# A change to a kernel

A Trainium2 kernel in raw Bass. Each change is traced through the code before it is run; then its result is given, and at the end why.

## The inputs

From the reference program:

~~~python
kernel_name = 'mk_macaron_d1_jaxref_r8_9536fc'
_drawn_inputs = setup_inputs
def setup_inputs(seed: int=0):
    np.random.seed(seed)
    _w = jnp.asarray
    def _L0_attn_setup():
        import jax, jax.numpy as jnp
        import numpy as np
        B, T, D, S = (8, 512, 256, 128)
        def _layernorm(x, gamma, beta, eps=1e-05):
            mu = jnp.mean(x, axis=-1, keepdims=True)
            var = jnp.var(x, axis=-1, keepdims=True)
            return (x - mu) * jax.lax.rsqrt(var + eps) * gamma + beta
        key = jax.random.key(seed)
        ks = jax.random.split(key, 9)
        sd = 0.02
        return {'x': jax.random.normal(ks[0], (B, T, D), dtype=jnp.float32), 'gamma': jnp.ones((D,), dtype=jnp.float32), 'beta': jnp.zeros((D,), dtype=jnp.float32), 'W_in': jax.random.normal(ks[1], (D, 3 * S), dtype=jnp.float32) * sd, 'b_in': jnp.zeros((3 * S,), dtype=jnp.float32), 'W_out': jax.random.normal(ks[2], (S, D), dtype=jnp.float32) * sd, 'b_out': jnp.zeros((D,), dtype=jnp.float32), 'W_skip': jax.random.normal(ks[3], (D, D), dtype=jnp.float32) * sd, 'b_skip': jnp.zeros((D,), dtype=jnp.float32)}
    _L0_attn_in = _L0_attn_setup()
    def _L0_ffn_setup():
        import jax, jax.numpy as jnp
        import numpy as np
        import math
        N_EMBD = 256
        N_HEAD = 16
        HEAD_DIM = N_EMBD // N_HEAD
        B, T = (2, 256)
        key = jax.random.key(seed)
        k1, k2, k3 = jax.random.split(key, 3)
        x = jax.random.normal(k1, (B, T, N_EMBD), dtype=jnp.float32)
        W_gate = jax.random.normal(k2, (N_HEAD, N_EMBD), dtype=jnp.float32) * 0.02
        W_qkv = jax.random.normal(k3, (3 * N_EMBD, N_EMBD), dtype=jnp.float32) * 0.02
        return {'x': x, 'W_gate': W_gate, 'W_qkv': W_qkv}
    _L0_ffn_in = _L0_ffn_setup()
    _d = {'L0_attn_x': _L0_attn_in['x'], 'L0_attn_gamma': _L0_attn_in['gamma'], 'L0_attn_beta': _L0_attn_in['beta'], 'L0_attn_W_in': _L0_attn_in['W_in'], 'L0_attn_b_in': _L0_attn_in['b_in'], 'L0_attn_W_out': _L0_attn_in['W_out'], 'L0_attn_b_out': _L0_attn_in['b_out'], 'L0_attn_W_skip': _L0_attn_in['W_skip'], 'L0_attn_b_skip': _L0_attn_in['b_skip'], 'L0_ffn_W_gate': _L0_ffn_in['W_gate'], 'L0_ffn_W_qkv': _L0_ffn_in['W_qkv']}
    _x0 = _d['L0_attn_x']
    _d['L0_attn_x'] = jax.random.normal(jax.random.fold_in(jax.random.key(seed), 1), (1, 2048, 256), dtype=_x0.dtype)
    del _x0
    return _d
def setup_inputs(seed=0):
    import zlib
    import numpy as np
    out = dict(_drawn_inputs(seed))
    spreads = {'L0_attn_gamma': (1.0, 0.6),
     'L0_attn_beta': (0.0, 0.8),
     'L0_attn_b_in': (0.0, 0.8),
     'L0_attn_b_out': (0.0, 0.1),
     'L0_attn_b_skip': (0.0, 0.1)}
    factors = {'L0_attn_W_in': 3.771,
     'L0_attn_W_out': 3.696,
     'L0_ffn_W_gate': 4.967,
     'L0_ffn_W_qkv': 4.142}
    for name, (base, spread) in spreads.items():
        noise = np.random.default_rng([zlib.crc32(name.encode()), seed]).standard_normal(out[name].shape)
        drawn = base * np.exp(spread * noise) if base else spread * noise
        out[name] = jnp.asarray(drawn.astype(out[name].dtype))
    for name, factor in factors.items():
        out[name] = (out[name] * factor).astype(out[name].dtype)
    return out
~~~

## The kernel

This version passes the check below. Parts that the changes do not touch are left out, as marked.

~~~python
import concourse.bass as bass
from concourse import mybir
from contextlib import ExitStack
T = 2048
D = 256
H = 16
HD = D // H
S = 128
P = 128
EPS = 1e-5
NT = T // P
QW = 512
NCH = T // QW
TC = QW // P
GH = 4
NG = H // GH
DC = D // P
VW = 32
# ... lines 19 to 25 stand in the diff
HALF = P // 2
Q_PART = (0, 0, 1)
# ... lines 28 to 34 stand in the diff
def key_tiles(c):
    return TC * (c + 1)
def key_tile(c, j):
    return (TC * c + j, j) if j < TC else (j - TC, 0)
UNITS = [(0, c, g) for c in range(NCH) for g in range(NG)] \
    + [(1, c, g) for c in (1, 2, 3, 0) for g in range(NG)]
# ... lines 41 to 75 stand in the diff
PER_STEP = 2
FIRST_WORK = [("wgate",), ("stats", 0, 0), ("norm", 0, 0), ("squares",)] + [("weights", r) for r in range(6)] \
    + [("turn", 0, 0, 0), ("range", 0), ("turn", 0, 0, 1), ("range", 1), ("gate", 0, 0)] \
    + prepare(0, 0)[5:]
SIDE_WORK = [(-4, -4, prepare(0, 1)), (18, 18, [("bias",)]), (18, 25, prepare(0, 2)), (57, 57, prepare(0, 3)),
             (57, 68, branch(0)), (81, 81, prepare(1, 0)), (118, 140, branch(1)), (140, 142, prepare(1, 1)),
# ... lines 82 to 88 stand in the diff
    "stats": (0, [("DVE", 2500)]), "norm": (0, [("ACT", 2350)]), "turn": (480, [("ACT", 480)]),
    "gate": (1850, [("DVE", 450), ("ACT", 250)]), "pick": (0, [("DVE", 1400)]),
    "kv": (1800, [("DVE", 600)]), "choose": (0, [("DVE", 950)]), "q": (1800, [("ACT", 560), ("DVE", 660)]),
# ... lines 92 to 102 stand in the diff
AHEAD, LOSS = 8, (("PE", 0.5), ("DVE", 1.0), ("ACT", 0.5))
WARM_SPARE, WARM_WORK = 200, 217
# ... lines 105 to 108 left out
def weights(e, past):
    if e[0] == "qk":
        return 0.44 * width(e[1]), "rows", [("ACT", EXP + EXP_COLUMN * width(e[1]) * 2)]
    if e[0] == "pv":
        return 1.75 * width(e[1]), "columns", []
# ... lines 114 to 120 stand in the diff
    return pe, "full", then
def unit_no(l, c, g):
    return UNITS.index((l, c, g))
def needs(e):
    k = e[0]
    if k in ("norm", "turn", "gate", "pick", "q", "qout", "kv", "choose", "kpack", "keys"):
        l, c = e[1:3]
# ... lines 128 to 133 stand in the diff
        return [("gates", e[1], 1) if k == "scan" else ("scan", e[1])]
    if k == "add":
        return [("rec", e[1], 1), ("skip", e[1], 1)]
    return [("squares",) if e[1] == 0 else ("range", 0)] if k == "range" else []
# ... lines 138 to 144 stand in the diff
        self.stretch, self.streamed, self.full = 0.0, 0.0, True
        self.done = dict(PE=0.0, ACT=0.0, DVE=0.0, POOL=0.0)
# ... lines 147 to 153 left out
        self.at, self.done, self.halves = dict(at), dict(done), list(halves)
        self.free = list(free)
# ... lines 156 to 178 left out
    def start(self, e):
# ... lines 180 to 184 left out
        return max([t] + self.halves) if weights(e, None)[0] else t
# ... lines 186 to 192 stand in the diff
        if e[0] == "qk":
# ... lines 194 to 216 left out
        if e[0] in ("max", "row"):
            l, c, g = UNITS[e[1]]
# ... lines 219 to 231 stand in the diff
        free = [b <= t for b in self.free]
# ... lines 233 to 237 left out
        late, _, b = min(found)
# ... lines 239 to 241 left out
    def place(self, e):
        at, ended = self.at, self.ended
# ... lines 244 to 247 left out
        elif e[0] in RINGED or (e[0] == "warm" and e[3]):
# ... lines 249 to 270 left out
        reach = TO_READER if pe else 0
# ... lines 272 to 286 stand in the diff
            self.free[self.bank["sums", e[1]]] = t + TO_PE
        if e[0] in RINGED:
            self.free[self.bank[e]] = t + TO_PE
        ended[e] = t
# ... lines 291 to 294 left out
def weave():
# ... lines 296 to 307 left out
    scores = [("qk", s, hp) for s in range(len(STEPS)) for hp in range(2)]
    sums, maxima, ends, rows = [], [], [], []
    for u, (l, c, g) in enumerate(UNITS):
        sums += [("pv", s) for s in range(FIRST[u], LAST[u] + 1)] + [("oev", u)]
        ends.append(("fin", u))
        if l == 1 and g == NG - 1:
# ... lines 314 to 321 stand in the diff
    due = [s for s, _ in SIDE]
    at = [0] * len(lists)
    def candidates():
# ... lines 325 to 328 left out
        for k, work in enumerate(lists):
# ... lines 330 to 333 left out
            if t is None:
# ... lines 335 to 341 stand in the diff
            elif k == 0:
                rank = clock.at["ACT"] - now
# ... lines 344 to 365 left out
        for _ in range(AHEAD):
# ... lines 367 to 375 left out
        fill = filler(found)
# ... lines 377 to 386 left out
ORDER, BANK = weave()
NO, FILL_NO, KIND_COUNT = {}, {}, {}
for _e in ORDER:
    NO[_e] = KIND_COUNT.get(_e[0], 0)
    KIND_COUNT[_e[0]] = NO[_e] + 1
# ... lines 392 to 399 stand in the diff
        _count[read_by_scalar(_e)] += 1
        FREED[_e] = _count[read_by_scalar(_e)]
HELD, _holder = {}, {}
for _e in ORDER:
    _to = ("sums", STEPS[_e[1]][0]) if _e[0] == "pv" and STEPS[_e[1]][1] == 0 else _e
    if _to in BANK:
        _banks = BANK[_to] if _e[0] == "qk" else [BANK[_to]]
# ... lines 407 to 416 stand in the diff
def filled(e):
    return FILL_NO[e] + 1
def prep_no(l, c):
    return NO["keys", l, c]
def macaron_block(nc, x, gamma, beta, w_in, b_in, w_out, b_out, w_skip, b_skip, w_gate, w_qkv, out):
    f32, f16 = mybir.dt.float32, mybir.dt.float16
    ALU, ACT, AX = mybir.AluOpType, mybir.ActivationFunctionType, mybir.AxisListType.X
    q_scratch = nc.dram_tensor("q_scratch", (2 * NCH, 2, DC, P, QW), f16, kind="Internal").ap()
    ctx = ExitStack()
    with ctx:
        def sb(name, shape, dt=f32):
            return ctx.enter_context(nc.sbuf_tensor(name, shape, dt))
        def pb(name, shape, dt=f32):
            return ctx.enter_context(nc.psum_tensor(name, shape, dt))
        def sem(name):
            return ctx.enter_context(nc.semaphore(name))
# ... lines 433 to 463 left out
        k_in = sb("k_in", [P, TC, HD])
# ... lines 465 to 471 stand in the diff
        r2 = sb("r2", [P, TC])
        rstd = sb("rstd", [P, TC])
        shift = sb("shift", [P, TC])
        s1 = sb("s1", [P, TC])
# ... lines 476 to 487 left out
        kv = sb("kv", [P, TC, 2 * HD])
        k_rows = sb("k_rows", [P, TC, P], f16)
        k_tl = sb("k_tl", [P, 2, NCH, QW], f16)
# ... lines 491 to 501 stand in the diff
        y_att = sb("y_att", [P, GH * TC, HD])
# ... lines 503 to 511 left out
        def bank_of(e):
            return ps[:, BANK[e], :]
# ... lines 514 to 527 left out
        s_fill = sem("s_fill")
        s_rd = sem("s_rd")
        s_ra = sem("s_ra")
# ... lines 531 to 536 left out
        s_rc = sem("s_rc")
# ... lines 538 to 557 stand in the diff
        s_h = sem("s_h")
# ... lines 559 to 565 left out
        def q_rows(rows, c, g, hh, first, n):
            col = ((g % 2) * 2 + hh // 2) * QW + first
# ... lines 568 to 576 stand in the diff
        def _(sp):
            sp.dma_start(bands(0), x[0, 0:QW, :].rearrange("(t p) d -> p t d", p=P)).then_inc(s_xld[0], 16)
# ... lines 579 to 629 left out
        def _(pool):
            g_ = nc.gpsimd
            n_own = [0]
            def own(ins):
                n_own[0] += 1
                ins.then_inc(s_pch, 1)
                pool.wait_ge(s_pch, n_own[0])
# ... lines 637 to 641 left out
            g_.affine_select(out=ident[:, :], in_=ident[:, :], compare_op=ALU.not_equal, fill=1.0,
                             base=0, pattern=[[-1, P]], channel_multiplier=1).then_inc(s_ident, 1)
            def stats_of(e):
                _, l, c = e
                k = NO[e]
# ... lines 647 to 663 stand in the diff
                pool.wait_ge(s_norms, 2)
                g_.tensor_tensor(w_root[:, :], w_ratio[:, :], w_exps[:, :], op=ALU.pow).then_inc(s_root, 1)
            def constants():
# ... lines 667 to 669 left out
                g_.tensor_copy(ident_h[:, :], ident[:, :])
                own(g_.memset(k_rows[:, :, :], 0.0))
# ... lines 672 to 677 stand in the diff
            def attention(e):
                if e[0] == "qk":
                    _, s, k = e
                    v, j = STEPS[s]
                    if j < TC:
                        pool.wait_ge(s_exp, exp_no(s, k))
                        pr = probs[:, s % NB, 2 * k:2 * k + 2, P * j:P * j + P]
                        g_.affine_select(out=pr, in_=pr, compare_op=ALU.is_ge, fill=0.0, base=0,
                                         pattern=[[0, 2], [1, P]], channel_multiplier=-1).then_inc(s_msk, 1)
                elif e[0] == "fin":
                    l, c, g = UNITS[e[1]]
                    pool.wait_ge(s_rd, FREED[e])
# ... lines 690 to 702 stand in the diff
                parts = k_rows[:, :, :].rearrange("p t (g d) -> p t g d", d=HD)
                if n == 0:
                    pool.wait_ge(s_rd, FREED["range", 1])
# ... lines 706 to 711 stand in the diff
                    pool.wait_ge(s_wcol, 48)
                    pool.wait_ge(s_wrow, 32)
                    g_.tensor_tensor(b_sum[:, :], b_out_r[:, :], b_skip_r[:, :], op=ALU.add)
                    pool.wait_ge(s_rd, FREED[e])
# ... lines 716 to 719 left out
                    last.then_inc(s_bias, 1)
# ... lines 721 to 738 left out
                elif kind == "add":
                    c = e[1]
                    pool.wait_ge(s_rd, FREED["rec", c, 1])
                    pool.wait_ge(s_ra, FREED["skip", c, 1])
                    g_.tensor_tensor(bands(c), bands(c), sk[:, :, :], op=ALU.add).then_inc(s_x2, 1)
            for e in ORDER:
                if e[0] in ("qk", "fin"):
                    attention(e)
                elif e[0] == "stats":
                    stats_of(e)
# ... lines 749 to 758 stand in the diff
        @block.scalar
        def _(act):
            a_ = nc.scalar
            act.dma_start(wqkv_n[:, :, :], w_qkv.rearrange("(r p) d -> p r d", p=P)).then_inc(s_wqkv, 16)
            act.dma_start(wg_n[:, :], w_gate).then_inc(s_wqkv, 16)
            def norm(e):
                k = NO[e]
                act.wait_ge(s_std, k + 1)
# ... lines 767 to 773 left out
            def evict(e):
                bank = bank_of(e)
                act.wait_ge(s_fill, filled(e))
                if e[0] == "wgate":
                    a_.activation(wg_t[:, :, :], bank[:, 0:DC * H].rearrange("p (a h) -> p a h", a=DC), ACT.Copy)\
                        .then_inc(s_ra, 1)
                elif e[0] == "turn":
                    dst = u2t if e[1] == 2 else ut
                    a_.activation(dst[:, e[3], :], bank[:, :], ACT.Copy).then_inc(s_ra, 1)
# ... lines 783 to 788 stand in the diff
                        act.wait_ge(s_md[v % 2], 32 * (v // 2))
                    a_.activation(m_row[:, v % 2, :], as_rows(bank), ACT.Copy).then_inc(s_ra, 1)
            def preparation(e):
                kind, l, c = e[0], e[1], e[2]
                n = prep_no(l, c)
                if kind == "gate":
                    act.wait_ge(s_rd, FREED[e])
                    a_.activation(ge[:, :, :], gd[:, :, :], ACT.Exp).then_inc(s_ge, 1)
                elif kind == "q":
# ... lines 798 to 801 left out
                    else:
                        act.wait_ge(s_rd, FREED["range", 1])
                    a_.activation(q_part[:, 0, b, :], bank_of(e)[:, :], ACT.Copy, scale=w_mul[:, 0:1])\
                        .then_inc(s_q1, 1)
                elif kind == "kpack":
                    act.wait_ge(s_kv, n + 1)
# ... lines 808 to 818 stand in the diff
                act.wait_ge(s_fill, filled(e))
                if kind == "gates" and b == 0:
# ... lines 821 to 824 left out
                    a_.activation(th[:, :], bank[:, :], ACT.Tanh, bias=b_half[:, 0:1], scale=0.5).then_inc(s_ra, 1)
                elif kind == "gates" and b == 2:
                    if c:
# ... lines 828 to 833 stand in the diff
                        last = a_.activation(sk[:, 2 * b + t, :], bank[:, t * D:(t + 1) * D], ACT.Copy,
                                             scale=s1[:, 2 * b + t:2 * b + t + 1])
# ... lines 836 to 846 stand in the diff
                    i = key_tile(UNITS[v][1], j)[1]
# ... lines 848 to 851 left out
                    banks = scores_of(s, k)
# ... lines 853 to 855 left out
                    last.then_inc(s_exp, 1)
                elif e[0] == "oev":
                    v = e[1]
                    act.wait_ge(s_pv, LAST[v] + 1)
                    if v:
# ... lines 861 to 874 stand in the diff
        def _(dve):
            v_ = nc.vector
            n_own = [0]
            def own(ins):
                n_own[0] += 1
                ins.then_inc(s_dch, 1)
                dve.wait_ge(s_dch, n_own[0])
            def stats_of(e):
# ... lines 883 to 890 left out
                for t in range(TC):
                    last = v_.bn_stats(stats[:, t, :], x_sb[:, TC * c + t, :])
# ... lines 893 to 902 stand in the diff
                dve.wait_ge(s_fill, filled(e))
                v_.tensor_copy(wqkv_t[:, :, r * P:(r + 1) * P],
                               bank_of(e)[:, 0:DC * P].rearrange("p (a h) -> p a h", a=DC)).then_inc(s_rd, 1)
            def squares():
                rows = wqkv_n[:, 0:2 * DC, :]
# ... lines 908 to 932 left out
            def preparation(e):
# ... lines 934 to 978 left out
                elif kind == "q":
                    b = e[3]
                    dve.wait_ge(s_q1, NO[e] + 1)
                    v_.scalar_tensor_tensor(q_part[:, 1, b, :], bank_of(e)[:, :], w_mul[:, 0:1], q_part[:, 0, b, :],
                                            ALU.mult, ALU.subtract).then_inc(s_rd, 1)
            mx2_p = mx2[:, :].rearrange("p (o a x) -> p o a x", o=2, a=2)
            mxf_p = mxf[:, :].rearrange("p (o x) -> p o x", o=2)
# ... lines 986 to 1011 stand in the diff
                    dve.wait_ge(s_c2, v + 1)
                    v_.scalar_tensor_tensor(mx2_p[:, :, 1, :], mxf_p, 1.0 / M_SCALE, mx2_p[:, :, 0, :],
                                            ALU.mult, ALU.subtract).then_inc(s_mx, 1)
                    dve.wait_ge(s_mx, v + 1)
            def finish(e):
                v = e[1]
                o = bank_of(e)[:, :].rearrange("p (g x) -> p g x", x=VW)
                dve.wait_ge(s_fill, filled(e))
# ... lines 1020 to 1026 left out
            def recurrence(e):
# ... lines 1028 to 1047 left out
                elif kind == "rec":
                    _, c, i = e
                    dve.wait_ge(s_fill, filled(e))
                    dve.wait_ge(s_xb, c + 1)
# ... lines 1052 to 1058 stand in the diff
                elif e[0] == "stats":
                    stats_of(e)
# ... lines 1061 to 1071 left out
        def _(pe):
# ... lines 1073 to 1108 left out
            def ranges(e):
# ... lines 1110 to 1114 left out
                else:
                    pe.wait_ge(s_rd, FREED["range", 0])
                    mm(bank[:, 0:2], ones[:, :], w_diag[:, :], start=True, stop=True).then_inc(s_fill, 1)
            def turn(e):
                _, l, c, dc = e
                pe.wait_ge(s_ln, NO["norm", l, c] + 1)
                bank_free(e)
                bank = bank_of(e)
                for t in range(TC):
# ... lines 1124 to 1130 stand in the diff
                    pe.wait_ge(s_ra, max(FREED["turn", l, c, 1], FREED["wgate",]))
                    if kind != "gate" and prep_no(l, c) == 0:
                        pe.wait_ge(s_rd, FREED["weights", 5])
# ... lines 1134 to 1138 left out
                elif kind == "kv":
                    t = e[3]
                    for dc in range(DC):
                        last = mm(bank[:, :], ut[:, dc, t * P:(t + 1) * P], wqkv_t[:, dc, D:3 * D],
                                  start=dc == 0, stop=dc == DC - 1)
                elif kind == "q":
                    b = e[3]
                    for dc in range(DC):
# ... lines 1147 to 1153 stand in the diff
                last.then_inc(s_fill, 1)
            def recurrence(e):
                kind = e[0]
# ... lines 1157 to 1187 left out
            def maxima(e):
# ... lines 1189 to 1192 left out
                if e[0] == "row":
                    pe.wait_ge(s_mx, v + 1)
                    tr(as_rows(bank), mx2[:, :], ident_h[:, :]).then_inc(s_fill, 1)
                    return
# ... lines 1197 to 1206 stand in the diff
                    bank_free(e)
                    bank = bank_of(e)
                    pe.wait_ge(s_oe, e[1] + 1)
                    for i in range(TC):
                        last = tr(bank[:, i * P:(i + 1) * P], o_sb[:, i * P:(i + 1) * P], ident[:, :])
                    last.then_inc(s_fill, 1)
# ... lines 1213 to 1238 left out
            for e in ORDER:
# ... lines 1240 to 1247 left out
                elif e[0] == "warm":
# ... lines 1249 to 1255 stand in the diff
_INS = ['L0_attn_x', 'L0_attn_gamma', 'L0_attn_beta', 'L0_attn_W_in', 'L0_attn_b_in', 'L0_attn_W_out',
        'L0_attn_b_out', 'L0_attn_W_skip', 'L0_attn_b_skip', 'L0_ffn_W_gate', 'L0_ffn_W_qkv']
_OUTS = [((1, T, D), 'float32')]
def kernel(**inputs):
# ... lines 1260 to 1265 left out
    for name in _INS:
        a = _np.ascontiguousarray(inputs[name])
        arrays[f"in_{name}_dram"] = a
        args.append(nc.dram_tensor(f"in_{name}_dram", a.shape, _mybir.dt.from_np(a.dtype), kind="ExternalInput").ap())
    for i, (shape, dtype) in enumerate(_OUTS):
        dt = _mybir.dt.from_np(_np.dtype(dtype))
        args.append(nc.dram_tensor(f"out_{i}_dram", shape, dt, kind="ExternalOutput").ap())
# ... lines 1273 to 1276 left out
~~~

## The check

Each version is built for the chip and then run in the instruction-level simulator with its race detector on. The run must end, and the outputs must be finite and agree with the reference within bounds. A version can fail by a data race, a semaphore race, a deadlock, NaN or inf, wrong values, a read of memory that it has not written, or a refusal by the build. The simulator fills memory that was never written with NaN and refuses most reads of bytes that still belong to an earlier tile.

## Change 1, to the kernel above

~~~diff
--- before.py
+++ after.py
@@ -19,7 +19,7 @@
 NBANK = 8
 NB = 4
 LAG = 3
-DIAG_BUFS = 4
+RELU_BUFS = 6
 WARM_UP = 5
 SCALE = 1.0 / HD ** 0.5
 LOWEST = -3e38
@@ -28,7 +28,7 @@
 K_PART = (0, 1, 0)
 KX = HD * len(Q_PART)
 M_SCALE = 32768.0
-IN_RANGE, LIFT = 40000.0, 0.125
+IN_RANGE, LIFT = 30000.0, 0.125
 ROWS_X = [slice(HALF * par, HALF * par + KX) for par in range(2)]
 ROWS_M = [slice(HALF * par + KX, HALF * par + KX + 2) for par in range(2)]
 ROWS_XM = [slice(HALF * par, HALF * par + KX + 2) for par in range(2)]
@@ -41,35 +41,47 @@
 STEPS = [(u, j) for u, (_, c, _) in enumerate(UNITS) for j in range(key_tiles(c))]
 FIRST = [next(s for s, (v, _) in enumerate(STEPS) if v == u) for u in range(len(UNITS))]
 LAST = [max(s for s, (v, _) in enumerate(STEPS) if v == u) for u in range(len(UNITS))]
+RELU_TILES = (0, 1)
 def max_banks(c):
     banks = []
-    def pair(kind, slot, heads, tiles, w):
+    def pair(kind, slot, pieces_of):
         for par in range(2):
-            hs = [hh for hh in heads if hh % 2 == par]
-            at = [(hh, i, first) for hh in hs for i, first in tiles]
-            banks.append((kind, slot, hs, [i for i, _ in tiles], w,
-                          [(hh, i, first, w * n) for n, (hh, i, first) in enumerate(at)]))
+            banks.append((kind, slot, pieces_of(par)))
     k0 = c * QW
-    every = range(GH)
-    for i in (0, 2):
-        pair("diag", 2, every, [(i, k0 + i * P), (i + 1, k0 + (i + 1) * P)], P)
-    pair("part", 0, every, [(1, k0), (3, k0)], P)
-    pair("part", 1, every, [(2, k0)], 2 * P)
-    pair("part", 1, every, [(3, k0 + P)], 2 * P)
-    for cc in range(c):
-        for i in range(TC):
-            for h0 in (0, 2):
-                pair("part", 3 + cc, (h0, h0 + 1), [(i, cc * QW)], QW)
+    for h0 in (0, 2):
+        pair("own", 0, lambda par: [(h0 + par, 3, k0, QW, 0)])
+        pair("own", 0, lambda par: [(h0 + par, 2, k0, 3 * P, 0), (h0 + par, 0, k0, P, 3 * P)])
+    pair("own", 0, lambda par: [(par, 1, k0, 2 * P, 0), (2 + par, 1, k0, 2 * P, 2 * P)])
+    ahead = []
+    for i in range(TC):
+        for h0 in (0, 2):
+            for cc in range(c):
+                if cc == 0 and c > 1 and i in RELU_TILES:
+                    ahead.append((len(banks), i, h0))
+                elif cc == 1 and i in RELU_TILES:
+                    pair("over", 1, lambda par: [(h0 + par, i, QW, QW, 0)])
+                else:
+                    pair("part", 1 + cc, lambda par: [(h0 + par, i, cc * QW, QW, 0)])
+    for at, i, h0 in reversed(ahead):
+        banks[at - 4:at - 4] = [("diff", 1, [(h0 + par, i, 0, QW, 0)]) for par in range(2)]
     return banks
 BANKS = [max_banks(c) for c in range(NCH)]
-def on_diagonal(e):
-    return e[0] == "max" and BANKS[UNITS[e[1]][1]][e[2]][0] == "diag"
+def kind_of(e):
+    return BANKS[UNITS[e[1]][1]][e[2]][0] if e[0] == "max" else None
+PAIRED = {}
+for _kind in ("diff", "over"):
+    for _u, (_, _c, _) in enumerate(UNITS):
+        for _n, _b in enumerate(BANKS[_c]):
+            if _b[0] == _kind:
+                PAIRED["max", _u, _n] = sum(1 for _e in PAIRED if kind_of(_e) == _kind)
+OVERS = {_n: _e for _e, _n in PAIRED.items() if kind_of(_e) == "over"}
+DIFFS = {_n: _e for _e, _n in PAIRED.items() if kind_of(_e) == "diff"}
 def prepare(l, c):
     return [("stats", l, c), ("norm", l, c), ("turn", l, c, 0), ("turn", l, c, 1), ("gate", l, c), ("pick", l, c),
             ("q", l, c, 0), ("kv", l, c, 0), ("choose", l, c, 0), ("qout", l, c, 0), ("q", l, c, 1),
             ("kv", l, c, 1), ("choose", l, c, 1), ("qin", l, c, 0), ("qout", l, c, 1),
             ("kv", l, c, 2), ("choose", l, c, 2), ("kv", l, c, 3), ("choose", l, c, 3), ("qin", l, c, 1),
-            ("kpack", l, c), ("keys", l, c)]
+            ("kpack", l, c), ("keys", l, c)] + ([("dpack", l), ("dkeys", l)] if c == 1 else [])
 def branch(c):
     return [("stats", 2, c), ("norm", 2, c), ("turn", 2, c, 0), ("turn", 2, c, 1), ("gates", c, 0), ("gates", c, 2),
             ("gates", c, 1), ("scan", c), ("skip", c, 0), ("skip", c, 1), ("rec", c, 0), ("rec", c, 1), ("add", c)]
@@ -82,7 +94,8 @@
              (142, 175, branch(2)), (175, 175, prepare(1, 2)), (175, 197, branch(3)), (210, 210, prepare(1, 3))]
 SIDE = [(a + (b - a) * n / len(work), e) for a, b, work in SIDE_WORK for n, e in enumerate(work)]
 SIDE_KINDS = {e[0] for e in FIRST_WORK} | {e[0] for _, e in SIDE}
-RINGED = {"weights", "wgate", "range", "bias", "turn", "gate", "kv", "q", "keys", "gates", "skip", "rec", "fin", "row", "max"}
+RINGED = {"weights", "wgate", "range", "bias", "turn", "gate", "kv", "q", "keys", "gates", "skip", "rec", "fin", "row", "max",
+          "dkeys"}
 WEIGHT = {
     "weights": (240, [("DVE", 400)]), "wgate": (120, [("ACT", 250)]), "squares": (0, [("DVE", 2600)]),
     "bias": (400, [("DVE", 200)]),
@@ -92,11 +105,12 @@
     "qout": (0, []), "qin": (0, []), "kpack": (0, [("ACT", 700), ("POOL", 700)]), "keys": (230, [("ACT", 480)]),
     "gates": (1800, [("ACT", 600)]), "scan": (0, [("DVE", 1200), ("POOL", 1300)]),
     "skip": (1800, [("ACT", 800)]), "rec": (950, [("DVE", 650)]), "add": (0, [("POOL", 2400)]),
+    "dpack": (0, [("ACT", 500), ("POOL", 600)]), "dkeys": (230, [("ACT", 480)]),
     "oev": (0, [("ACT", 480)]), "fin": (460, [("DVE", 700), ("POOL", 750)]), "out": (0, []),
-    "join": (0, [("DVE", 750)]), "fold": (0, [("DVE", 1130)]), "row": (100, [("ACT", 230)]),
+    "join": (0, [("DVE", 750)]), "row": (100, [("ACT", 230)]),
 }
 TO_READER, TO_PE, TO_NEXT = 205, 240, 130
-TURN_MODE, ROW_TRIP, QUERY_TRIP, MASK = 110, 2300, 6000, 1090
+TURN_MODE, ROW_TRIP, QUERY_TRIP, STATS_TRIP = 110, 2300, 6000, 1500
 FIRST_X, FIRST_W = 6500.0, 8900.0
 EXP, EXP_COLUMN = 65, 0.83
 SAME_MODE, MAXIMA_FIRST, LOOK = 400, 2000, 200
@@ -114,7 +128,8 @@
     if e[0] == "range":
         return 100, "full", [("DVE", 2300 if e[1] else 700)]
     if e[0] == "max":
-        return 226, "rows", [("ACT", 480) if on_diagonal(e) else ("DVE", 600)]
+        kind, _, pieces = BANKS[UNITS[e[1]][1]][e[2]]
+        return 226, "rows", [("ACT", 480) if kind == "diff" else ("DVE", 600 if kind == "part" else sum(75 + 1.04 * w for *_, w, _ in pieces))]
     if e[0] == "warm":
         return WARM_WORK * e[2], "full", []
     pe, then = WEIGHT[e[0]]
@@ -128,6 +143,8 @@
         return {"norm": [("stats", l, c)], "turn": [("norm", l, c)], "pick": [("gate", l, c)],
                 "qout": [("q",) + e[1:]], "choose": [("kv",) + e[1:], ("pick", l, c)],
                 "kpack": [("choose", l, c, TC - 1)], "keys": [("kpack", l, c)]}.get(k, [("turn", l, c, 1)])
+    if k in ("dpack", "dkeys"):
+        return [("keys", e[1], 1) if k == "dpack" else ("dpack", e[1])]
     if k in ("gates", "skip"):
         return [("turn", 2, e[1], 1)]
     if k in ("scan", "rec"):
@@ -138,7 +155,7 @@
 class Clock:
     def __init__(self):
         self.at = dict(PE=FIRST_W, ACT=FIRST_W, DVE=FIRST_X, POOL=FIRST_X)
-        self.ended, self.free, self.masked, self.bank = {}, [0.0] * NBANK, {}, {}
+        self.ended, self.free, self.bank = {}, [0.0] * NBANK, {}
         self.halves = [0.0, 0.0]
         self.mode = self.past = None
         self.summing = False
@@ -186,7 +203,7 @@
     def use(self, e):
         if e[0] == "qk":
             return [0, 1]
-        return [BANKS[UNITS[e[1]][1]][e[2]][2][0] % 2]
+        return [BANKS[UNITS[e[1]][1]][e[2]][2][0][0] % 2]
     def ready(self, e):
         ended = self.ended
         t = min(self.free) if e[0] in RINGED else 0.0
@@ -219,13 +236,17 @@
             if ("keys", l, c) not in ended or ("qin", l, c, g // 2) not in ended:
                 return None
             t = max(t, ended["keys", l, c] + TO_PE, ended["qin", l, c, g // 2])
+            if kind_of(e) == "diff":
+                if ("dkeys", l) not in ended:
+                    return None
+                t = max(t, ended["dkeys", l] + TO_PE)
             return max(t, ended["join", e[1]] + TO_PE) if e[0] == "row" else t
         if e[0] == "stats" and e[1]:
             before = ("add", e[2]) if e[1] == 1 else ("fin", NG * e[2] + NG - 1)
             return max(t, ended[before] + TO_NEXT) if before in ended else None
         if e[0] == "qin":
             return max(t, ended["qout", e[1], e[2], e[3]] + QUERY_TRIP)
-        back = TO_PE if weights(e, None)[0] else TO_NEXT
+        back = STATS_TRIP if e[0] == "norm" else TO_PE if weights(e, None)[0] else TO_NEXT
         return max([t] + [ended[x] + back for x in needs(e)])
     def choose(self, t, n):
         t = max(t or 0.0, self.at["PE"])
@@ -272,15 +293,15 @@
         if e[0] == "qk" and self.bank[e][1] - self.bank[e][0] > 1:
             then = [(then[0][0], then[0][1] + EXP)]
         for engine, took in then:
-            if e[0] == "fold":
-                t = max(t, self.masked[e[1:]])
+            if kind_of(e) == "over":
+                t = max(t, ended[DIFFS[PAIRED[e]]] + TO_NEXT)
+            elif kind_of(e) == "diff" and PAIRED[e] >= RELU_BUFS:
+                t = max(t, ended[OVERS[PAIRED[e] - RELU_BUFS]] + TO_NEXT)
             if e[0] == "oev":
                 t += TO_READER
             t = at[engine] = max(at[engine], t + reach) + took
             self.done[engine] += took
             reach = TO_NEXT
-            if on_diagonal(e):
-                at["POOL"] = self.masked[e[1], e[2] // 2] = max(at["POOL"], t + TO_NEXT) + MASK
         if e[0] in ("pv", "oev"):
             self.summing = e[0] == "pv" and e[1] not in LAST
         if e[0] == "oev":
@@ -314,8 +335,6 @@
             ends.append(("out", c))
         for n in range(len(BANKS[c])):
             maxima.append(("max", u, n))
-            if n in (7, 9):
-                maxima.append(("fold", u, (n - 7) // 2))
         maxima.append(("join", u))
         rows.append(("row", u))
     lists = [scores, sums, maxima, ends, rows, [e for _, e in SIDE]]
@@ -335,7 +354,7 @@
                 continue
             if k == 5:
                 rank = -1e9
-            elif e[0] in ("oev", "join", "fold", "out"):
+            elif e[0] in ("oev", "join", "out"):
                 rank, t = -1e8, now
             elif k >= 3:
                 rank = -1e6
@@ -392,8 +411,8 @@
     if _e[0] in RINGED:
         FILL_NO[_e] = len(FILL_NO)
 def read_by_scalar(e):
-    return e[0] in ("wgate", "turn", "keys", "row", "skip") or (e[0] == "gates" and e[2] != 1) \
-        or on_diagonal(e)
+    return e[0] in ("wgate", "turn", "keys", "row", "skip", "dkeys") or (e[0] == "gates" and e[2] != 1) \
+        or kind_of(e) == "diff"
 FREED, _count = {}, {True: 0, False: 0}
 for _e in ORDER:
     if _e[0] in RINGED:
@@ -407,10 +426,15 @@
         HELD[_e] = list(dict.fromkeys(_holder[_b] for _b in _banks if _b in _holder))
         if _e[0] != "warm":
             _holder.update((_b, _to) for _b in _banks)
+NORMS = [_e for _e in ORDER if _e[0] == "stats"]
+DEVIATIONS = [sum(1 for _e in NORMS[:_k] if _e[1] == 2) for _k in range(len(NORMS))]
 DIAGONAL = [j < TC for _, j in STEPS]
 DIAGONAL_BEFORE = [sum(DIAGONAL[:s]) for s in range(len(STEPS))]
-DIAG_BANKS = [_e for _e in ORDER if on_diagonal(_e)]
-DIAG_NO = {_e: _n for _n, _e in enumerate(DIAG_BANKS)}
+TURNED, _last = {}, None
+for _e in ORDER:
+    TURNED[_e] = _last
+    if _e[0] in ("keys", "dkeys"):
+        _last = _e
 TURNS = [_e for _e in ORDER if _e[0] == "turn" and _e[3] == DC - 1]
 def exp_no(s, k):
     return PER_STEP * s + k + 1
@@ -465,7 +489,7 @@
         stats = sb("stats", [P, TC, 6])
         mv = sb("mv", [P, TC, 2])
         var = sb("var", [P, TC])
-        var2 = sb("var2", [P, TC])
+        var1 = sb("var1", [P, TC])
         neg = sb("neg", [P, TC])
         half = sb("half", [P, 2 * TC])
         r1 = sb("r1", [P, TC])
@@ -491,11 +515,15 @@
         v_l = sb("v_l", [P, 2, NT, VW])
         q_part = sb("q_part", [P, 2, DC, QW], f16)
         q_t = sb("q_t", [P, NCH, DC, GH * QW], f16)
-        mxp = sb("mxp", [P, 2, GH // 2, TC, NCH + 2])
+        mxp = sb("mxp", [P, 2, GH // 2, TC, NCH])
         mxf = sb("mxf", [P, GH * TC])
         mx2 = sb("mx2", [P, 2 * GH * TC], f16)
         m_row = sb("m_row", [2 * GH * TC, 2, P], f16)
-        d_sb = sb("d_sb", [P, DIAG_BUFS, QW])
+        mask = sb("mask", [P, QW])
+        relu = sb("relu", [P, RELU_BUFS, QW])
+        k_first = sb("k_first", [P, TC, HD])
+        k_diff = sb("k_diff", [P, TC, HD])
+        kd_tl = sb("kd_tl", [P, 2, QW], f16)
         probs = sb("probs", [P, NB, GH, QW])
         o_sb = sb("o_sb", [P, QW])
         rec = sb("rec", [P, GH * TC])
@@ -538,20 +566,22 @@
         s_c1 = sem("s_c1")
         s_c2 = sem("s_c2")
         s_mx = sem("s_mx")
-        s_dm = sem("s_dm")
-        s_df = sem("s_df")
         s_norms = sem("s_norms")
         s_root = sem("s_root")
         s_var = sem("s_var")
         s_ident = sem("s_ident")
         s_const = sem("s_const")
         s_std = sem("s_std")
+        s_dev = sem("s_dev")
         s_ln = sem("s_ln")
         s_ge = sem("s_ge")
         s_q1 = sem("s_q1")
         s_kv = sem("s_kv")
         s_k1 = sem("s_k1")
         s_krow = sem("s_krow")
+        s_kd = sem("s_kd")
+        s_dk1 = sem("s_dk1")
+        s_drow = sem("s_drow")
         s_bias = sem("s_bias")
         s_xb = sem("s_xb")
         s_kp = sem("s_kp")
@@ -568,9 +598,6 @@
             return q_t[rows[hh % 2], c, g // 2, col:col + n]
         def k_cols(rows, hh, l, kt, n):
             return k_tl[rows[hh % 2], l, kt // TC, kt % TC * P:kt % TC * P + n]
-        def diag_pair(n):
-            o = 2 * n % DIAG_BUFS
-            return d_sb[:, o:o + 2, :].rearrange("p o (x k) -> p (o x) k", k=P)
         def scores_done(u):
             return exp_no(LAST[u], PER_STEP - 1)
         @block.sync
@@ -647,17 +674,12 @@
                 pool.wait_ge(s_var, k + 1)
                 if k:
                     pool.wait_ge(s_ln, k)
+                own(g_.tensor_tensor(rstd[:, :], var[:, :], half[:, 0:TC], op=ALU.pow))
+                g_.tensor_tensor(shift[:, :], neg[:, :], rstd[:, :], op=ALU.mult).then_inc(s_std, 1)
                 if l == 2:
-                    own(g_.tensor_tensor(r1[:, :], var[:, :], half[:, 0:TC], op=ALU.pow))
-                    own(g_.tensor_tensor(var2[:, :], r1[:, :], r1[:, :], op=ALU.mult))
-                    own(g_.tensor_tensor(var2[:, :], var2[:, :], mv[:, :, 1], op=ALU.mult))
-                    own(g_.tensor_scalar(var2[:, :], var2[:, :], EPS, None, ALU.add))
-                    g_.tensor_tensor(s1[:, :], var2[:, :], half[:, TC:2 * TC], op=ALU.pow)
-                    own(g_.tensor_tensor(r2[:, :], var2[:, :], half[:, 0:TC], op=ALU.pow))
-                    own(g_.tensor_tensor(rstd[:, :], r1[:, :], r2[:, :], op=ALU.mult))
-                else:
-                    own(g_.tensor_tensor(rstd[:, :], var[:, :], half[:, 0:TC], op=ALU.pow))
-                g_.tensor_tensor(shift[:, :], neg[:, :], rstd[:, :], op=ALU.mult).then_inc(s_std, 1)
+                    own(g_.tensor_tensor(r1[:, :], var1[:, :], half[:, 0:TC], op=ALU.pow))
+                    own(g_.tensor_tensor(r2[:, :], var[:, :], half[:, TC:2 * TC], op=ALU.pow))
+                    g_.tensor_tensor(s1[:, :], r1[:, :], r2[:, :], op=ALU.mult).then_inc(s_dev, 1)
             def roots():
                 g_.memset(w_exps[:, 0:1], 0.25)
                 own(g_.memset(w_exps[:, 1:3], -0.5))
@@ -672,6 +694,9 @@
                 for par in range(2):
                     g_.memset(k_rows[:, :, ROWS_M[par]], -M_SCALE)
                 g_.memset(mxp[:, :, :, :, :], LOWEST)
+                own(g_.memset(mask[:, :], 0.0))
+                own(g_.affine_select(out=mask[:, QW - P:QW], in_=mask[:, QW - P:QW], compare_op=ALU.is_ge, fill=LOWEST,
+                                     base=0, pattern=[[-1, P]], channel_multiplier=1))
                 g_.memset(v_l[:, :, :, HD:HD + 1], 2.0)
                 own(g_.memset(v_l[:, :, :, HD + 1:VW], 0.0))
                 g_.sem_inc(s_const, 1)
@@ -690,13 +715,6 @@
                     xs = x_sb[:, TC * c:TC * c + TC, g * GH * HD:(g + 1) * GH * HD]
                     g_.tensor_tensor(xs, xs, y_att[:, :, :].rearrange("p (i h) d -> p i (h d)", h=GH),
                                      op=ALU.add).then_inc(s_xa, 1)
-            def diagonal(e):
-                n = DIAG_NO[e]
-                if n % 2:
-                    pool.wait_ge(s_ra, FREED[e])
-                    d = diag_pair(n // 2)
-                    g_.affine_select(out=d, in_=d, compare_op=ALU.is_ge, fill=LOWEST, base=0,
-                                     pattern=[[0, 2 * GH], [-1, P]], channel_multiplier=1).then_inc(s_dm, 1)
             def keys_rest(e):
                 n = prep_no(*e[1:])
                 pool.wait_ge(s_k1, n + 1)
@@ -706,6 +724,16 @@
                 own(g_.tensor_scalar(k_in[:, :, :], kv[:, :, 0:HD], w_mul[:, 1:2], None, ALU.mult))
                 g_.tensor_tensor(parts[:, :, 1::4, :], k_in[:, :, :].unsqueeze(2).to_broadcast([P, TC, 2, HD]),
                                  parts[:, :, 0::4, :], op=ALU.subtract).then_inc(s_krow, 1)
+                if e[2] == 0:
+                    own(g_.tensor_copy(k_first[:, :, :], k_in[:, :, :]))
+                elif e[2] == 1:
+                    g_.tensor_tensor(k_diff[:, :, :], k_first[:, :, :], k_in[:, :, :], op=ALU.subtract)\
+                        .then_inc(s_kd, 1)
+            def differences_rest(e):
+                pool.wait_ge(s_dk1, e[1] + 1)
+                parts = k_rows[:, :, :].rearrange("p t (g d) -> p t g d", d=HD)
+                g_.tensor_tensor(parts[:, :, 1::4, :], k_diff[:, :, :].unsqueeze(2).to_broadcast([P, TC, 2, HD]),
+                                 parts[:, :, 0::4, :], op=ALU.subtract).then_inc(s_drow, 1)
             def recurrence(e):
                 kind = e[0]
                 if kind == "bias":
@@ -749,10 +777,10 @@
                     if NO[e] == 0:
                         constants()
                         roots()
-                elif on_diagonal(e):
-                    diagonal(e)
                 elif e[0] == "kpack":
                     keys_rest(e)
+                elif e[0] == "dpack":
+                    differences_rest(e)
                 elif e[0] in ("bias", "scan", "add") or (e[0] == "norm" and e[1] == 2) \
                         or (e[0] == "gates" and e[2] == 0):
                     recurrence(e)
@@ -783,6 +811,8 @@
                 elif e[0] == "keys":
                     _, l, c = e
                     a_.activation(k_tl[:, l, c, :], bank[:, 0:QW // 2].bitcast(f16), ACT.Copy).then_inc(s_ra, 1)
+                elif e[0] == "dkeys":
+                    a_.activation(kd_tl[:, e[1], :], bank[:, 0:QW // 2].bitcast(f16), ACT.Copy).then_inc(s_ra, 1)
                 elif e[0] == "row":
                     v = e[1]
                     if v >= 2:
@@ -808,11 +838,17 @@
                     if n == 0:
                         act.wait_ge(s_const, 1)
                     else:
-                        act.wait_ge(s_fill, max(filled(p) for p in FILL_NO if p[0] == "keys" and NO[p] == n - 1))
+                        act.wait_ge(s_fill, filled(TURNED[e]))
                     a_.activation(v_l[:, l, TC * c:TC * c + TC, 0:HD], kv[:, :, HD:2 * HD], ACT.Copy)
                     parts = k_rows[:, :, :].rearrange("p t (g d) -> p t g d", d=HD)
                     a_.activation(parts[:, :, 0::2, :], kv[:, :, 0:HD].unsqueeze(2).to_broadcast([P, TC, 4, HD]),
                                   ACT.Copy, scale=w_mul[:, 1:2]).then_inc(s_k1, 1)
+            def differences(e):
+                act.wait_ge(s_kd, e[1] + 1)
+                act.wait_ge(s_fill, filled(TURNED[e]))
+                parts = k_rows[:, :, :].rearrange("p t (g d) -> p t g d", d=HD)
+                a_.activation(parts[:, :, 0::2, :], k_diff[:, :, :].unsqueeze(2).to_broadcast([P, TC, 4, HD]),
+                              ACT.Copy).then_inc(s_dk1, 1)
             def recurrence(e):
                 kind, c, b = e
                 bank = bank_of(e)
@@ -828,6 +864,8 @@
                         act.wait_ge(s_fill, filled(("rec", c - 1, 1)))
                     a_.activation(tc_sb[:, :], bank[:, :], ACT.Tanh, bias=b_gate[:, 2:3]).then_inc(s_ra, 1)
                 elif kind == "skip":
+                    if b == 0:
+                        act.wait_ge(s_dev, c + 1)
                     if c and b == 0:
                         act.wait_ge(s_x2, c)
                     for t in range(2):
@@ -836,11 +874,11 @@
                     last.then_inc(s_ra, 1)
             def attention(e):
                 if e[0] == "max":
-                    n = DIAG_NO[e]
+                    n = PAIRED[e]
                     act.wait_ge(s_fill, filled(e))
-                    if n >= DIAG_BUFS:
-                        act.wait_ge(s_df, (n - DIAG_BUFS) // 2 + 1)
-                    a_.activation(d_sb[:, n % DIAG_BUFS, :], bank_of(e)[:, :], ACT.Copy).then_inc(s_ra, 1)
+                    if n >= RELU_BUFS:
+                        act.wait_ge(s_rd, FREED[OVERS[n - RELU_BUFS]])
+                    a_.activation(relu[:, n % RELU_BUFS, :], bank_of(e), ACT.Relu).then_inc(s_ra, 1)
                 elif e[0] == "qk":
                     _, s, k = e
                     v, j = STEPS[s]
@@ -861,14 +899,16 @@
                         act.wait_ge(s_fill, filled(("fin", v - 1)))
                     a_.activation(o_sb[:, :], bank_of(("sums", e[1])), ACT.Copy).then_inc(s_oe, 1)
             for e in ORDER:
-                if e[0] in ("qk", "oev") or on_diagonal(e):
+                if e[0] in ("qk", "oev") or kind_of(e) == "diff":
                     attention(e)
                 elif e[0] == "norm":
                     norm(e)
-                elif e[0] in ("wgate", "turn", "keys", "row"):
+                elif e[0] in ("wgate", "turn", "keys", "row", "dkeys"):
                     evict(e)
                 elif e[0] in ("gate", "q", "kpack"):
                     preparation(e)
+                elif e[0] == "dpack":
+                    differences(e)
                 elif e[0] == "skip" or (e[0] == "gates" and e[2] != 1):
                     recurrence(e)
         @block.vector
@@ -893,10 +933,16 @@
                 own(last)
                 if k:
                     dve.wait_ge(s_std, k)
+                    if DEVIATIONS[k]:
+                        dve.wait_ge(s_dev, DEVIATIONS[k])
                 for t in range(TC):
                     last = v_.bn_aggr(mv[:, t, :], stats[:, t, :])
                 own(last)
-                v_.tensor_scalar(var[:, :], mv[:, :, 1], EPS, None, ALU.add)
+                if l == 2:
+                    v_.tensor_scalar(var1[:, :], mv[:, :, 1], EPS, None, ALU.add)
+                    v_.tensor_scalar(var[:, :], mv[:, :, 1], 1.0 + EPS, EPS * EPS, ALU.mult, ALU.add)
+                else:
+                    v_.tensor_scalar(var[:, :], mv[:, :, 1], EPS, None, ALU.add)
                 v_.tensor_scalar(neg[:, :], mv[:, :, 0], -1.0, None, ALU.mult).then_inc(s_var, 1)
             def loading(e):
                 r = e[1]
@@ -986,26 +1032,27 @@
             def maxima(e):
                 v = e[1]
                 if e[0] == "max":
-                    _, slot, heads, tiles, w, _ = BANKS[UNITS[v][1]][e[2]]
-                    h0, h1 = heads[0] // 2, heads[-1] // 2 + 1
-                    i_step = tiles[-1] - tiles[0] or 1
+                    kind, slot, pieces = BANKS[UNITS[v][1]][e[2]]
                     dve.wait_ge(s_fill, filled(e))
-                    v_.tensor_reduce(mxp[:, heads[0] % 2, h0:h1, tiles[0]:tiles[-1] + 1:i_step, slot],
-                                     bank_of(e)[:, :].rearrange("p (h i k) -> p h i k", i=len(tiles), k=w),
-                                     axis=AX, op=ALU.max).then_inc(s_rd, 1)
-                elif e[0] == "fold":
-                    i2 = e[2]
-                    dve.wait_ge(s_dm, 2 * v + i2 + 1)
-                    v_.tensor_reduce(mxp[:, :, :, 2 * i2:2 * i2 + 2, 2].rearrange("p o h i -> p (o h) i"),
-                                     diag_pair(2 * v + i2).rearrange("p (x i) k -> p x i k", i=2), axis=AX, op=ALU.max)\
-                        .then_inc(s_df, 1)
+                    if kind == "own" and v == 0:
+                        dve.wait_ge(s_const, 1)
+                    if kind == "over":
+                        dve.wait_ge(s_ra, FREED[DIFFS[PAIRED[e]]])
+                    for hh, i, _, w, col in pieces:
+                        to, scores = mxp[:, hh % 2, hh // 2, i, slot:slot + 1], bank_of(e)[:, col:col + w]
+                        if kind == "part":
+                            last = v_.tensor_reduce(to, scores, axis=AX, op=ALU.max)
+                        else:
+                            added = relu[:, PAIRED[e] % RELU_BUFS, :] if kind == "over" else mask[:, QW - w:QW]
+                            last = v_.tensor_tensor_reduce(scores, scores, added, 1.0, LOWEST, ALU.add, ALU.max,
+                                                           accum_out=to)
+                    last.then_inc(s_rd, 1)
                 else:
                     c = UNITS[v][1]
                     dve.wait_ge(s_rd, FREED["max", v, len(BANKS[c]) - 1])
-                    dve.wait_ge(s_df, 2 * v + 2)
                     if v:
                         dve.wait_ge(s_fill, filled(("row", v - 1)))
-                    slots = mxp[:, :, :, :, 0:c + 3].rearrange("p o h i s -> p o (h i) s")
+                    slots = mxp[:, :, :, :, 0:c + 1].rearrange("p o h i s -> p o (h i) s")
                     v_.tensor_reduce(mxf_p, slots, axis=AX, op=ALU.max).then_inc(s_c1, 1)
                     dve.wait_ge(s_c1, v + 1)
                     v_.tensor_scalar(mx2_p[:, :, 0, :], mxf_p, 1.0 / M_SCALE, None, ALU.mult).then_inc(s_c2, 1)
@@ -1052,7 +1099,7 @@
                     xs = x_sb[:, TC * c + 2 * i:TC * c + 2 * i + 2, :].rearrange("p t d -> p (t d)")
                     v_.tensor_tensor(xs, bank_of(e)[:, :], xs, op=ALU.add).then_inc(s_rd, 1)
             for e in ORDER:
-                if e[0] in ("fold", "join") or (e[0] == "max" and not on_diagonal(e)):
+                if e[0] == "join" or (e[0] == "max" and kind_of(e) != "diff"):
                     maxima(e)
                 elif e[0] == "fin":
                     finish(e)
@@ -1124,7 +1171,9 @@
                     last = tr(bank[:, t * P:(t + 1) * P], u[:, t, dc * P:(dc + 1) * P], ident[:, :])
                 last.then_inc(s_fill, 1)
             def preparation(e):
-                kind, l, c = e[0], e[1], e[2]
+                kind, l, c = e[0], e[1], e[-1]
+                if kind in ("gate", "kv", "q"):
+                    c = e[2]
                 bank_free(e)
                 bank = bank_of(e)
                 if kind in ("gate", "kv", "q"):
@@ -1147,7 +1196,10 @@
                         last = mm(bank[:, :], wqkv_t[:, dc, b * P:(b + 1) * P], ut[:, dc, :],
                                   start=dc == 0, stop=dc == DC - 1)
                 else:
-                    pe.wait_ge(s_krow, prep_no(l, c) + 1)
+                    if kind == "keys":
+                        pe.wait_ge(s_krow, prep_no(l, c) + 1)
+                    else:
+                        pe.wait_ge(s_drow, l + 1)
                     keys = bank[:, 0:QW // 2].bitcast(f16)
                     for t in range(TC):
                         last = tr(keys[:, t * P:(t + 1) * P], k_rows[:, t, :], ident_h[:, :])
@@ -1197,10 +1249,11 @@
                 if e[2] == 0:
                     pe.wait_ge(s_qt[prep_no(l, c)][g // 2], 16 * 2 * len(Q_PART))
                     pe.wait_ge(s_ra, FREED["keys", l, c])
-                w, pieces = BANKS[c][e[2]][4:]
-                for hh, i, key, col in pieces:
-                    last = mm(bank[:, col:col + w], q_rows(ROWS_X, c, g, hh, i * P, P),
-                              k_cols(ROWS_X, hh, l, key // P, w), start=True, stop=True)
+                    if c > 1:
+                        pe.wait_ge(s_ra, FREED["dkeys", l])
+                for hh, i, key, w, col in BANKS[c][e[2]][2]:
+                    keys = kd_tl[ROWS_X[hh % 2], l, 0:w] if kind_of(e) == "diff" else k_cols(ROWS_X, hh, l, key // P, w)
+                    last = mm(bank[:, col:col + w], q_rows(ROWS_X, c, g, hh, i * P, P), keys, start=True, stop=True)
                 last.then_inc(s_fill, 1)
             def attention(e):
                 if e[0] == "fin":
@@ -1249,7 +1302,7 @@
                     warm(e)
                 elif e[0] == "turn":
                     turn(e)
-                elif e[0] in ("gate", "kv", "q", "keys"):
+                elif e[0] in ("gate", "kv", "q", "keys", "dkeys"):
                     preparation(e)
                 elif e[0] in ("bias", "gates", "skip", "rec"):
                     recurrence(e)
~~~

### Trace

**Step 1. The hunks.**
- Constants: `DIAG_BUFS` becomes `RELU_BUFS = 6`; `IN_RANGE` 40000 to 30000.
- `max_banks`: kinds own, diff, over, part; `PAIRED`, `OVERS`, `DIFFS`; `prepare(l, 1)` gains `dpack`, `dkeys`.
- Scheduler: `dkeys` joins `RINGED`; weights, needs, clock and `use` follow; `fold` and `masked` go.
- `read_by_scalar`, `NORMS`, `DEVIATIONS`, `TURNED`.
- Buffers: `var1`, `mask`, `relu`, `k_first`, `k_diff`, `kd_tl`; `mxp` has 4 slots; `d_sb` and `var2` go.
- Semaphores: `s_dm`, `s_df` go; `s_dev`, `s_kd`, `s_dk1`, `s_drow` come.
- Pool: statistics, mask, key difference. ACT: Relu eviction, `dkeys`, `differences`. DVE: statistics, maxima. PE: `dkeys`, new maxima operands.

**Step 2. Does the bank list cover every score?** For c=0 there are 10 own banks: i=3 with w=512, i=2 with w=384 at column 0 beside i=0 with w=128 at column 384, and i=1 with two heads at w=256. Each fits 512 fp32 columns. Every bank holds heads of one parity, so one row group writes it. The mask slice `mask[:, QW - w:QW]` always ends in the triangular 128 columns, which fall on tile i's own diagonal (keys `k0` to `k0+w`, w=128(i+1)). The select keeps p-k>=0, so later keys get -3e38. Covered.

For c=2, i=0: `ahead` records (10,0,0), and the over pair takes 10, 11. The records are at 10, 12, 14, 16 and are inserted at 6, 8, 10, 12 in reverse. The order is 0-5, D0 D1, 6 7, D2 D3, 8 9, D4 D5, over0 over1, D6 D7, over2 over3, and so on. Every diff precedes its over. For c=3 the records 10, 14, 18, 22 go in at 6, 10, 14, 18, with the same property.

Slot 2 for tiles 0 and 1 is never written by a unit, and `join` reads slots 0..c. `g_.memset(mxp[:, :, :, :, :], LOWEST)` filled it, so it is harmless. For c=1, `c > 1` is false and slot 1 is an ordinary part.

**Step 3. Is the paired maximum right?** The diff multiplies q with `kd_tl`, k0-k1; Relu gives max(s0-s1, 0). The over bank uses key 512, that is `k_tl[..., l, 1, 0:512]`, and adds relu, giving max(s0, s1) column by column. Both counters run in unit order with parity inside, so diff n and over n share i and head. The result is only the softmax shift, used alike in numerator and denominator, so a rounding of it cancels. Could k0-k1 exceed fp16? With a bound of 30000 per key the difference is at most 60000, below 65504; that is what the constant buys. The lines applying `IN_RANGE` are left out.

**Step 4. The relu ring.** ACT writes slot n%6. For n=6 it waits `s_rd` for `FREED[OVERS[0]]`, and over0 precedes D6 in the list above. DVE waits `s_ra` for `FREED[DIFFS[n]]` before reading. Both counts follow `read_by_scalar`, which names diff and `dkeys`, and each such event increments `s_ra` once. Over and own are one `s_rd` each, on the last piece. All waits point backwards in `ORDER`, so no cycle forms here.

**Step 5. Could PE wait on a later `dkeys`?** At bank 0 of a unit with c>1, PE waits `FREED["dkeys", l]`, though the clock demands `dkeys` only from a diff on. If `dkeys` were ordered between bank 0 and bank 6, PE would hang. But `ready` demands `("keys", l, c)` for c=2 or 3, and `dkeys` ends `prepare(l, 1)`, ahead of `prepare(l, 2)` in the single side list. For l=1 the unit order is 1, 2, 3, 0 and prepare(1,1) also comes first. No hang follows.

**Step 6. `k_rows` shared by `kpack` and `dpack`.** ACT `differences(0)` waits `s_kd`>=1 and the fill of `TURNED` = keys(0,1), after PE has read `k_rows`. It writes even groups; Pool waits `s_dk1`>=1 and writes groups 1 and 5; PE waits `s_drow`>=1. Then kpack(0,2) waits the fill of dkeys(0), since `TURNED` includes it. Groups 3 and 7, holding the constant rows, are untouched. For l=1 the values are 2, with one increment per layer.

`k_first` is written under `own` at c=0 before c=1 reads it. `k_diff` of l=1 is written after keys(1,1), long after `differences_rest(0)`; ACT's earlier read precedes the `s_dk1` on which Pool waited. `k_in` is completed by `own` before the subtraction. `kd_tl` is evicted whole, 512 columns, before PE's wait passes.

**Step 7. Statistics.** Old rstd was (v+e)^-.5 times (v/(v+e)+e)^-.5. The product under the root is v(1+e)+e², which is the new `var`. Old s1 is sqrt of that over v+e: `r1` from `var1` times `r2`, with the exponent slice that produced s1 before. The algebra agrees.

Pool now signals `s_std` before `var` and `var1` have been fully read. Can DVE overwrite them? It waits `s_std`>=k and `s_dev`>=`DEVIATIONS[k]`, the count of earlier branch statistics, before the next `bn_aggr`. ACT skip waits `s_dev`>=c+1 before reading `s1`. A rewrite of `s1` in branch c+1 follows Pool's `add`, which waited `FREED["skip", c, 1]`. Pool reads of `r1` and `r2` follow `own` waits.

**Step 8. The DVE instruction.** `tensor_tensor_reduce(scores, scores, added, 1.0, LOWEST, ALU.add, ALU.max, accum_out=to)` has one PSUM input and one SBUF input. The Trainium skill's PSUM page allows at most one tensor input from PSUM and asks for 4-byte writes; both hold. In and out are the same access pattern, and PSUM admits no 2-port mode. -3e38 plus a score stays finite. The Trainium skill does not give this builder's argument order; the arguments read as scale, start value, add, max.

The first own bank waits `s_const`, behind the mask's two `own` calls. Later users are on DVE behind it. `join` waits for the last bank, always DVE-read, and its old `s_df` wait goes with the removed folds.

**Step 9. Remaining places.** PE `preparation` takes c from `e[-1]`, corrected to `e[2]` for the indexed kinds; `dkeys` never uses it. `place` finds `ended[DIFFS[...]]` because the maxima list is ordered. Space grows by roughly 8.4 KiB per partition (relu +4, mask 2, kd_tl 2, small ones 0.5); the full total cannot be formed. Four semaphores replace two. Whether left-out lines still name `on_diagonal` or `masked` cannot be seen.

**Step 10. Weighing.** No step found a fault. The riskiest new access is the Relu buffer reused after six banks, closed by `act.wait_ge(s_rd, FREED[OVERS[n - RELU_BUFS]])`; next is the reuse of `k_rows`, closed by `filled(TURNED[e])`. What remains open is the builder's acceptance of the fused reduction and the unseen space total. The forecast is a pass.

Verdict before the run: it passes the check (chance of passing: 85 in 100).

### Result

The version passed the check.

## Why change 1 passed

A near version deadlocked:

~~~text
DeadlockException: Deadlock detected!
simulate(): machine quiescent with 50 timeline(s) still parked — deadlock:
  core 0 I-110: parked on SemWait { wait: SyncWait { sync_type: semaphore, id: 131, ant_name: Some("s_ra"), wait_mode: sem_ge_imm, wait_value: Some(12), wait_reg: None }, receive_overhead_ns: 0 }
  core 0 I-1238: parked on SemWait { wait: SyncWait { sync_type: semaphore, id: 132, ant_name: Some("s_qk"), wait_mode: sem_ge_imm, wait_value: Some(16), wait_reg: None }, receive_overhead_ns: 8 }
[cut]
~~~

From that version to this one:

~~~diff
--- before.py
+++ after.py
@@ -29,5 +29,5 @@
 KX = HD * len(Q_PART)
 M_SCALE = 32768.0
-IN_RANGE, LIFT = 40000.0, 0.125
+IN_RANGE, LIFT = 30000.0, 0.125
 ROWS_X = [slice(HALF * par, HALF * par + KX) for par in range(2)]
 ROWS_M = [slice(HALF * par + KX, HALF * par + KX + 2) for par in range(2)]
@@ -812,4 +812,6 @@
                     _, l, c = e
                     a_.activation(k_tl[:, l, c, :], bank[:, 0:QW // 2].bitcast(f16), ACT.Copy).then_inc(s_ra, 1)
+                elif e[0] == "dkeys":
+                    a_.activation(kd_tl[:, e[1], :], bank[:, 0:QW // 2].bitcast(f16), ACT.Copy).then_inc(s_ra, 1)
                 elif e[0] == "row":
                     v = e[1]
@@ -842,10 +844,10 @@
                     a_.activation(parts[:, :, 0::2, :], kv[:, :, 0:HD].unsqueeze(2).to_broadcast([P, TC, 4, HD]),
                                   ACT.Copy, scale=w_mul[:, 1:2]).then_inc(s_k1, 1)
-                elif kind == "dpack":
-                    act.wait_ge(s_kd, l + 1)
-                    act.wait_ge(s_fill, filled(TURNED[e]))
-                    parts = k_rows[:, :, :].rearrange("p t (g d) -> p t g d", d=HD)
-                    a_.activation(parts[:, :, 0::2, :], k_diff[:, :, :].unsqueeze(2).to_broadcast([P, TC, 4, HD]),
-                                  ACT.Copy).then_inc(s_dk1, 1)
+            def differences(e):
+                act.wait_ge(s_kd, e[1] + 1)
+                act.wait_ge(s_fill, filled(TURNED[e]))
+                parts = k_rows[:, :, :].rearrange("p t (g d) -> p t g d", d=HD)
+                a_.activation(parts[:, :, 0::2, :], k_diff[:, :, :].unsqueeze(2).to_broadcast([P, TC, 4, HD]),
+                              ACT.Copy).then_inc(s_dk1, 1)
             def recurrence(e):
                 kind, c, b = e
@@ -902,8 +904,10 @@
                 elif e[0] == "norm":
                     norm(e)
-                elif e[0] in ("wgate", "turn", "keys", "row"):
+                elif e[0] in ("wgate", "turn", "keys", "row", "dkeys"):
                     evict(e)
                 elif e[0] in ("gate", "q", "kpack"):
                     preparation(e)
+                elif e[0] == "dpack":
+                    differences(e)
                 elif e[0] == "skip" or (e[0] == "gates" and e[2] != 1):
                     recurrence(e)
~~~

The easiest place to break is the ACT side of the two new event kinds. `read_by_scalar` names `"dkeys"`, so every later `FREED` value on `s_ra` counts its eviction. Pool waits `s_dk1` in `differences_rest`, and PE waits `s_drow`. These counts hold only if the scalar loop handles both kinds: `elif e[0] == "dpack":` calls `differences(e)`, and `("wgate", "turn", "keys", "row", "dkeys")` sends `dkeys` to `evict`, whose new branch ends in `.then_inc(s_ra, 1)`.

In the near version the `dpack` code stood in `preparation`, but the loop sent only `("gate", "q", "kpack")` there. Nothing evicted `dkeys`. So `s_dk1` never rose, Pool's first `differences_rest` could not pass, PE never got `s_drow`, and `s_ra` stayed behind its counted value.

The message shows a wait for `s_ra` at 12 and one for `s_qk` at 16. It names neither engine nor event, so the first is likely a wait that counts the missing eviction, and the second likely a consequence. The deciding rule comes from the code: each counted event needs an engine branch that makes its increment.

On a chip. No chip run of this version is shown, and a pass in the simulator leaves that open.

The trace in hindsight. The forecast was right. One clause of step 6 is false: `k_diff` of l=1 is not written after keys(1,1). Pool writes it in `keys_rest` for kpack(1,1), which waits `s_k1`, while keys(1,1) only waits the `s_krow` raised just before. Pool's own order, with the `own` waits in between, still puts the write after `differences_rest(0)`, so the step's conclusion stands. Steps 4 to 8 decide the new waits, and the trace's numbers hold on recount: ten own banks at c=0, diff pairs inserted at 6, 8, 10 and 12 for c=2, six relu slots, about 8.4 KiB of growth. But step 6 says what `differences(0)` does, and step 4 that "each such event increments `s_ra` once", without quoting the dispatch lines that make either happen; the near version failed exactly there. The pass settles step 8's doubt about the fused reduction and step 9's about the unseen space total. Steps 3 and 9 rested partly on left-out lines, and said so.

To carry over. When a change adds event kinds that per-engine loops dispatch and a shared table counts, check that the loop of each engine with work in a kind has a branch for it, and that for each counted kind the branch of the engine that the table names makes the increment the table counts.
